# A change to a kernel

A Trainium2 kernel in raw Bass. Each change is traced through the code before it is run; then its result is given, and at the end why.

## The inputs

From the reference program:

~~~python
kernel_name = 'mk_adj_ffn_d2_adj_r2_e361f4'
~~~

The reference program's inputs, by name, type and shape:

~~~text
x: float32 [4096, 128]
adj: int32 [4096, 4096]
L0_gnn_Wq: float32 [128, 128]
L0_gnn_Wk: float32 [128, 128]
L0_ffn_ln_w: float32 [128]
L0_ffn_ln_b: float32 [128]
L0_ffn_W: float32 [128, 128]
L0_ffn_b: float32 [128]
L1_gnn_Wq: float32 [128, 128]
L1_gnn_bq: float32 [128]
L1_gnn_Wk: float32 [128, 128]
L1_gnn_bk: float32 [128]
L1_gnn_Wv: float32 [128, 128]
L1_gnn_bv: float32 [128]
L1_ffn_W1: float32 [128, 512]
L1_ffn_b1: float32 [512]
L1_ffn_Wg: float32 [512, 8]
L1_ffn_bg: float32 [8]
L1_ffn_Wd: float32 [8, 512, 128]
L1_ffn_bd: float32 [8, 128]
~~~

## The kernel

This version passes the check below. Parts that the changes do not touch are left out, as marked.

~~~python
from contextlib import ExitStack
import concourse.bass as bass
from concourse import mybir
F32 = mybir.dt.float32
F16 = mybir.dt.float16
BF16 = mybir.dt.bfloat16
I32 = mybir.dt.int32
ALU = mybir.AluOpType
ACT = mybir.ActivationFunctionType
AX = mybir.AxisListType
ds = bass.ds
P = 128
N = 4096
D = 128
T = N // P
# ... lines 16 to 21 stand in the diff
HID = 512
HC = HID // P
E = 8
KEEP_WARM = 40
LN_EPS = 1e-5
COS_EPS = 1e-4
X_PARTS = 4
UNIT = 64.0
# ... lines 30 to 32 left out
ROW = 2 * D + 4
TAG, GATE = 2 * D, 2 * D + 1
TILES = 40
GROUPS = TILES // TPC
# ... lines 37 to 42 stand in the diff
ROWS = {"last_row": D, "b_ffn": D, "bv1": D}
class Core:
    def __init__(self, nc, ctx, io):
        self.nc, self.ctx, self.io = nc, ctx, io
        self.spent = []
    def sb(self, name, shape, dt=F32, ctx=None):
        return (ctx or self.ctx).enter_context(self.nc.sbuf_tensor(name, shape, dt))
    def ps(self, name, shape, ctx):
        return ctx.enter_context(self.nc.psum_tensor(name, shape, F32))
    def sem(self, name, ctx):
        return ctx.enter_context(self.nc.semaphore(name))
# ... lines 54 to 96 left out
def invert_rows(k, s, pool, g):
    nc = k.nc
    var, padded = s["variance"][:, 0], s["variance"][:, 1]
# ... lines 100 to 111 left out
def normalise_a(k, adj, adj_in):
    nc, io = k.nc, k.io
    with ExitStack() as ctx:
        f = [k.sb(f"a_f{i}", [P, TPC, D], F32, ctx) for i in range(2)]
        f_t = [k.sb(f"a_f_t{i}", [P, TPC * P], F32, ctx) for i in range(2)]
        square = k.sb("a_square", [P, 2 * TPC, D], F32, ctx)
        unit = k.sb("a_unit", [P, 2 * TPC, D], F32, ctx)
        norm = k.sb("a_norm", [P, 4, 2 * TPC], F32, ctx)
        p_ft = k.ps("a_p_ft", [P, TPC * P], ctx)
        p_kq = [k.ps(f"a_p_kq{i}", [P, TPC, 2 * D], ctx) for i in range(2)]
        p_t = k.ps("a_p_t", [P, 2, TPC * P], ctx)
# ... lines 123 to 130 stand in the diff
        def _(sp):
            x = io["x"].rearrange("(t p) d -> p t d", p=P)
            for i in range(X_PARTS):
# ... lines 134 to 143 left out
        def _(dve):
# ... lines 145 to 157 left out
            def measure(g):
# ... lines 159 to 172 left out
            def scale(g, b):
# ... lines 174 to 187 left out
            def lows(g):
                dve.wait_ge(s["hi_ready"], g + 1)
                for w, lo, hi in ((0, k.mov_lo, k.mov_hi), (1, k.sta_lo, k.sta_hi)):
                    last = nc.vector.tensor_tensor(lo[:, ds(CHUNK * g, CHUNK)], p_t[:, w, :],
                                                   hi[:, ds(CHUNK * g, CHUNK)], ALU.subtract)
                last.then_inc(s["lo_ready"], 1)
# ... lines 194 to 282 left out
def attention(k, tag, adj, adj_in):
    nc = k.nc
    is_a = tag == "a_"
    RING = 4
# ... lines 287 to 291 left out
    with ExitStack() as ctx:
# ... lines 293 to 297 left out
        rows = k.sb(tag + "rows", [P, 4, TPC, D], F32, ctx)
# ... lines 299 to 304 left out
        x_stats = row_stats(k, tag, ctx)
# ... lines 306 to 320 left out
            def chunk(c, first):
                for q in range(CHUNKS):
                    m = CHUNKS * c + q
                    if first and q < ADJ:
                        continue
                    sp.wait_ge(s["masked"], 2 * (m - ADJ) + 2)
                    sp.dma_start(adj[q % ADJ][:], adj_dram[ds(m, 1)]).then_inc(adj_in[q % ADJ], 16)
# ... lines 328 to 376 left out
            def chunk(c, par):
                steps(c, par, 0)
                steps(c, par, 1)
                with pe.Fori(2, QUADS) as q:
                    steps(c, par, q)
# ... lines 382 to 391 left out
            def exps(f, st):
                act.wait_ge(s["s_ready"], 4 * f + st + 1)
                if exists(f - 1):
                    wait_split(act, f - 1, st)
                nc.scalar.activation(prob[st][:], p_s[st % 2][:], ACT.Exp,
                                     bias=0.0 if is_a else k.shift[:, 0:1],
                                     scale=1.0 / UNIT ** 2 if is_a else k.g_unit[:, 0:1]).then_inc(s["exp_ready"], 1)
# ... lines 399 to 405 left out
            def chunk(c, first):
                for q in range(QUADS):
                    f = QUADS * c + q
                    for st in range(4):
                        exps(f, st)
                        if st > 0:
                            highs(f, st - 1)
                        elif exists(f - 1):
                            highs(f - 1, 3)
                        if not is_a and not first and 4 * q + st == FINISH + 5:
                            elu(c - 1)
# ... lines 417 to 422 left out
            def lows(f):
                pool.wait_ge(s["hi_ready"], 4 * f + POOL_STEP + 1)
                wait_used(pool, f, POOL_STEP)
                nc.gpsimd.tensor_tensor(lo[POOL_STEP][:], prob[POOL_STEP][:], hi[POOL_STEP][:],
                                        ALU.subtract).then_inc(s["lo_pool_ready"], 1)
# ... lines 428 to 446 left out
            def chunk(c, first):
                for q in range(QUADS):
                    lows(QUADS * c + q)
                    if is_a:
                        split_weights(c, q)
                if not first:
                    invert_rows(k, x_stats, pool, c - 1)
# ... lines 454 to 456 left out
        def _(dve):
# ... lines 458 to 464 left out
            def lows(f, st):
                if st == POOL_STEP:
                    return
                dve.wait_ge(s["hi_ready"], 4 * f + st + 1)
                wait_used(dve, f, st)
                nc.vector.tensor_tensor(lo[st][:], prob[st][:], hi[st][:], ALU.subtract).then_inc(s["lo_ready"], 1)
# ... lines 471 to 547 left out
            def chunk(c, par):
# ... lines 549 to 569 left out
def prepare_weights(k):
    nc = k.nc
    with ExitStack() as ctx:
# ... lines 573 to 576 left out
        bound = k.sb("w_bound", [P, 2, HC], F32, ctx)
        own, every = (k.sb("w_" + n, [P, 4], F32, ctx) for n in ("own", "every"))
# ... lines 579 to 585 stand in the diff
        block = ctx.enter_context(nc.Block())
        LOADED = 16 * 4
        @block.vector
        def _(dve):
            dve.wait_ge(k.late_in, LOADED)
            nc.vector.tensor_scalar(scaled[:], k.w_ffn_t[:], k.lnw[:, 0:1], None, ALU.mult).then_inc(s["scaled"], 1)
            nc.vector.memset(k.bias_ffn[:], 0.0).then_inc(s["bias"], 1)
# ... lines 593 to 598 stand in the diff
            dve.wait_ge(s["bounds"], 2)
# ... lines 600 to 605 left out
            nc.vector.tensor_tensor(row[:, 0, :], p_bias[0:1, :], k.b_ffn[0:1, :], ALU.add).then_inc(s["bias"], 1)
# ... lines 607 to 613 left out
            nc.vector.tensor_tensor(row[:, 1, :], row[:, 0, :], k.bias_ffn[0:1, 0, :], ALU.subtract).then_inc(s["bias"], 1)
# ... lines 615 to 617 left out
            nc.vector.tensor_copy(k.bias_mid[:], row[:, 1, :]).then_inc(s["bias"], 1)
            dve.wait_ge(s["bias"], 5)
            nc.vector.tensor_tensor(row[:, 2, :], row[:, 1, :], k.bias_mid[:], ALU.subtract).then_inc(s["bias"], 1)
# ... lines 621 to 630 left out
            nc.vector.tensor_scalar(k.e_unit[:], every[:], 1e-15, 2.0 ** -14, ALU.max, ALU.mult).then_inc(s["e_scale"], 1)
# ... lines 632 to 655 left out
            nc.tensor.matmul(p_w[:], k.center[:], scaled[:], start=True, stop=True).then_inc(s["first"], 1)
            nc.tensor.matmul(p_bias[0:1, :], k.lnb[:], k.w_ffn_t[:], start=True, stop=True).then_inc(s["first"], 1)
            nc.tensor.matmul(p_qk[:], k.wq1[:], k.wk1[:], start=True, stop=True).then_inc(s["first"], 1)
            nc.tensor.matmul(p_bq[0:1, :], k.bq1[:], k.wk1[:], start=True, stop=True).then_inc(s["first"], 1)
# ... lines 660 to 668 left out
def recurrence(k, x_stats):
    nc = k.nc
# ... lines 671 to 694 stand in the diff
                sp.sem_clear(spent)
            rows = k.sorted.rearrange("(n p) w -> p n w", p=P)
# ... lines 697 to 702 left out
        def _(pe):
            def start(m):
# ... lines 705 to 707 left out
                nc.tensor.matmul(p_y[m % YB][:], k.ident[:], z_unit[m][:], start=True, stop=True).then_inc(s["y_ready"], 1)
            def turn(i, g, first):
# ... lines 710 to 717 stand in the diff
                    last = nc.tensor.transpose(p_t[g % TB][:, P * t:P * t + P], z_unit[g][:, D * t:D * t + D], k.ident[:])
                last.then_inc(s["t_ready"], 1)
# ... lines 720 to 739 left out
        def _(act):
            def tanhs(n, g):
                act.wait_ge(s["y_ready"], n + 1)
                nc.scalar.activation(tanh[g % R][:], p_y[g % YB][:], ACT.Tanh).then_inc(s["tanh_ready"], 1)
# ... lines 744 to 768 stand in the diff
        @block.vector
        def _(dve):
# ... lines 771 to 774 left out
            def add_tanh(n, g):
                dve.wait_ge(s["tanh_ready"], n + 1)
                nc.vector.scalar_tensor_tensor(h[g % R][:], tanh[g % R][:], 0.01, p_y[g % YB][:], ALU.mult, ALU.add)\
                    .then_inc(s["h_ready"], 1)
# ... lines 779 to 792 stand in the diff
                for g in range(G):
                    if first and g + 2 < G:
                        start(g + 2)
# ... lines 796 to 806 stand in the diff
                nc.vector.tensor_tensor(xr, xr, tiles(p_y[g % YB]), ALU.add).then_inc(s["h_ready"], 1)
                dve.wait_ge(s["h_ready"], ITEMS + g + 1)
# ... lines 809 to 833 stand in the diff
    RING = 3
    TARGET = 64.0
    with ExitStack() as ctx:
        f = [k.sb(f"n_f{i}", [P, TPC, D], F32, ctx) for i in range(RING)]
        f_t = [k.sb(f"n_f_t{i}", [P, TPC * P], F32, ctx) for i in range(RING)]
# ... lines 839 to 850 left out
        p_h = k.ps("n_p_h", [P, CHUNK], ctx)
# ... lines 852 to 859 left out
        def chunk(c):
            return slice(CHUNK * c, CHUNK * c + CHUNK)
# ... lines 862 to 865 left out
        def _(dve):
            def rows(i):
                if i >= RING:
                    dve.wait_ge(s["ft_ready"], i - RING + 1)
                    dve.wait_ge(s["rows_lo"], i - RING + 1)
                dve.wait_ge(x_stats["inverting"], 3 * i + 3)
# ... lines 872 to 877 stand in the diff
                    .then_inc(s["mov_lo"], 1)
            for i in range(RING):
# ... lines 880 to 893 left out
            rows(2)
            nc.vector.memset(band[:], 0.0).then_inc(s["preset"], 1)
# ... lines 896 to 904 stand in the diff
            nc.vector.tensor_scalar(f_sums[:], k.ones[:], f_sum[:, 0:1], None, ALU.mult).then_inc(s["sums_ready"], 1)
# ... lines 906 to 918 left out
        def _(pool):
# ... lines 920 to 932 stand in the diff
# ... lines 933 to 1011 left out
        unit = k.sb("m_unit", [P, TPC, D], F32, ctx)
# ... lines 1013 to 1022 left out
        def wide(eng):
            return eng.value_load(k.wide_scores[0:1, 0:1], min_val=0, max_val=1) > 0
# ... lines 1025 to 1099 left out
                    nc.vector.tensor_copy(unit[:, :, D - 1], top[:, 2, :]).then_inc(s["unit_ready"], 1)
# ... lines 1101 to 1107 left out
def choose_experts(k, order, routed):
    nc = k.nc
    with ExitStack() as ctx:
        pack = [k.sb(f"c_pack{i}", [P, TPC, ROW], F32, ctx) for i in range(CHUNKS)]
        f_hi, f_lo = ([k.sb(f"c_f_{n}{i}", [P, TPC * P], F16, ctx) for i in range(2)] for n in ("hi", "lo"))
# ... lines 1113 to 1122 stand in the diff
        tall = k.sb("c_tall", [P, E, T], F32, ctx)
# ... lines 1124 to 1126 left out
        past_n = k.sb("c_past_n", [P, TILES, E], F32, ctx)
# ... lines 1128 to 1137 stand in the diff
        @block.tensor
        def _(pe):
            def turn_rows(c):
                pe.wait_ge(s["f_ready"], c + 1)
                if c > 1:
                    pe.wait_ge(s["ft_lo"], c - 1)
                for t in range(TPC):
                    last = nc.tensor.transpose(p_ft[c % 2][:, P * t:P * t + P], pack[c][:, t, 0:D], k.ident[:])
                last.then_inc(s["ft_ready"], 1)
            def hidden(c):
# ... lines 1148 to 1153 stand in the diff
                    nc.tensor.matmul(p_h[h][:], w_hi, hi, start=True, stop=False)
                    nc.tensor.matmul(p_h[h][:], w_hi, lo, start=False, stop=False)
                    nc.tensor.matmul(p_h[h][:], w_lo, hi, start=False, stop=True).then_inc(s["h_ready"], 1)
# ... lines 1157 to 1167 stand in the diff
                if c > 0:
                    pe.wait_ge(s["taken"], c + 1)
# ... lines 1170 to 1176 left out
                last.then_inc(s["rank_ready"], 1)
# ... lines 1178 to 1191 stand in the diff
        @block.scalar
        def _(act):
            def front(c):
                act.wait_ge(s["ft_ready"], c + 1)
# ... lines 1196 to 1224 stand in the diff
                return a.unsqueeze(2).broadcast_to([P, TPC, E])
            def rows(c):
                for t in range(TPC):
                    last = normalised(k, pack[c][:, t, 0:D], c, t)
                last.then_inc(s["f_ready"], 1)
            def rows_low(c):
                dve.wait_ge(s["ft_hi"], c + 1)
                if c > 1:
                    dve.wait_ge(s["h_ready"], HC * (c - 1))
# ... lines 1234 to 1253 stand in the diff
            def places(c):
                dve.wait_ge(s["rank_ready"], c + 1)
# ... lines 1256 to 1259 left out
                nc.vector.tensor_tensor(taken[:], taken[:], p_rank[:, TPC, :], ALU.add).then_inc(s["taken"], 1)
                nc.vector.tensor_tensor(place[:, 1], place[:, 0], one_hot[c % 2][:], ALU.mult).then_inc(s["placed"], 1)
# ... lines 1262 to 1277 stand in the diff
                nc.vector.tensor_scalar(line[:, 0, :], k.kth[:], float(P), None, ALU.mult).then_inc(s["placed"], 1)
                dve.wait_ge(s["placed"], 3 * CHUNKS + 2)
# ... lines 1280 to 1282 left out
                nc.vector.tensor_reduce(count[:, 1, :], tall[:], AX.X, ALU.add).then_inc(s["placed"], 1)
# ... lines 1284 to 1287 left out
                nc.vector.tensor_reduce(count[:, 2, :], prefix[:], AX.X, ALU.add).then_inc(s["placed"], 1)
# ... lines 1289 to 1292 left out
                nc.vector.tensor_reduce(line[:, 1, :], past_e[:], AX.X, ALU.add).then_inc(s["placed"], 1)
# ... lines 1294 to 1296 left out
                nc.vector.tensor_reduce(line[:, 2, :], past_n[:], AX.X, ALU.add).then_inc(s["placed"], 1)
# ... lines 1298 to 1301 left out
                nc.vector.scalar_tensor_tensor(line[:, 4, :], line[:, 2, :], -float(P), line[:, 3, :], ALU.mult,
                                               ALU.add).then_inc(s["placed"], 1)
# ... lines 1304 to 1347 stand in the diff
        got = [k.sb(f"e_got{i}", [P, TPC, ROW], F32, ctx) for i in range(RING)]
        f_hi, f_lo = ([k.sb(f"e_f_{n}{i}", [P, TPC * P], F16, ctx) for i in range(2)] for n in ("hi", "lo"))
# ... lines 1350 to 1356 stand in the diff
        names = ("ft_ready", "ft_hi", "ft_lo", "h_ready", "gelu_ready", "hi_ready", "lo_ready", "y_ready", "done")
        s = {n: k.sem("e_" + n, ctx) for n in names}
# ... lines 1359 to 1371 left out
        def _(pe):
            def turn_rows(q):
                pe.wait_ge(got_in[q % RING], 16 * TPC * (q // RING + 1))
                if q > 1:
                    pe.wait_ge(s["ft_lo"], q - 1)
                for t in range(TPC):
                    last = nc.tensor.transpose(p_ft[q % 2][:, P * t:P * t + P], got[q % RING][:, t, 0:D], k.ident[:])
                last.then_inc(s["ft_ready"], 1)
# ... lines 1380 to 1388 left out
                    nc.tensor.matmul(p_h[h][:], w_lo, hi, start=False, stop=True).then_inc(s["h_ready"], 1)
            def products(q):
                own = [ds(pe.value_load(order[0:1, j:j + 1], min_val=0, max_val=(E - 1) * D), D)
# ... lines 1392 to 1416 left out
            def front(q):
                act.wait_ge(s["ft_ready"], q + 1)
                if q > 1:
                    act.wait_ge(s["h_ready"], HC * (q - 1))
                nc.scalar.copy(f_hi[q % 2][:], p_ft[q % 2][:]).then_inc(s["ft_hi"], 1)
            def gelu(q, h):
                act.wait_ge(s["h_ready"], HC * q + h + 1)
                if q > 0:
                    act.wait_ge(s["lo_ready"], HC * (q - 1) + h + 1)
                nc.scalar.activation(hid[h][:], p_h[h][:], ACT.Gelu, bias=k.b1[:, h:h + 1],
                                     scale=k.e_unit[:, 3:4]).then_inc(s["gelu_ready"], 1)
# ... lines 1428 to 1453 left out
        def _(dve):
            def rows_low(q):
                dve.wait_ge(s["ft_hi"], q + 1)
                if q > 1:
                    dve.wait_ge(s["h_ready"], HC * (q - 1))
                nc.vector.tensor_tensor(f_lo[q % 2][:], p_ft[q % 2][:], f_hi[q % 2][:], ALU.subtract).then_inc(s["ft_lo"], 1)
            def lows(q, h):
                dve.wait_ge(s["hi_ready"], HC * q + h + 1)
                nc.vector.scalar_tensor_tensor(hid_lo[q % 2][:, h, :], hid[h][:], k.e_scale[:, 0:1], hid_hi[q % 2][:, h, :],
                                               ALU.mult, ALU.subtract).then_inc(s["lo_ready"], 1)
            def finish(q):
                par, rows = q % 2, got[q % RING]
# ... lines 1466 to 1497 left out
def experts(k):
# ... lines 1499 to 1505 stand in the diff
        k.x = k.sb("x_rows", [P, T, D])
        k.row_hi, k.row_lo = (k.sb(n, [P, T, D], F16) for n in ("row_hi", "row_lo"))
        k.mov_hi, k.mov_lo = (k.sb(n, [P, N], F16) for n in ("mov_hi", "mov_lo"))
        k.sta_hi, k.sta_lo = (k.sb(n, [P, N], F16) for n in ("sta_hi", "sta_lo"))
        k.x_stats = k.sb("x_stats", [P, T // 2, 6])
# ... lines 1511 to 1513 left out
        k.rows = k.sb("rows", [1, sum(ROWS.values())])
# ... lines 1515 to 1517 left out
        k.ident, k.wkq_t, k.center, k.unaug, k.unaug_t = (packed[n] for n in ("ident", "wkq_t", "center", "unaug", "unaug_t"))
        k.w_ffn_t, k.wq1, k.wk1, k.wv1_t, k.w1 = (packed[n] for n in ("w_ffn_t", "wq1", "wk1", "wv1_t", "w1"))
        k.lnw, k.lnb, k.bq1, k.b1, k.wg, k.bg = (packed[n] for n in ("lnw", "lnb", "bq1", "b1", "wg", "bg"))
        k.last_row, k.b_ffn, k.bv1 = (packed[n] for n in ("last_row", "b_ffn", "bv1"))
        k.ranks = packed["ranks"].rearrange("p (t e) -> p t e", e=E)
        k.wv_aug = k.sb("wv_aug", [P, D + 1])
        k.ones = k.sb("ones", [P, P])
# ... lines 1525 to 1527 left out
        k.minus_half, k.eps, k.eps_sum, k.inv_d = (k.sb(n, [P, TPC]) for n in ("minus_half", "eps", "eps_sum", "inv_d"))
# ... lines 1529 to 1535 left out
        k.wide_scores = k.sb("wide_scores", [P, 1], I32)
        k.w1_hi, k.w1_lo = (k.sb(n, [P, HID], F16) for n in ("w1_hi", "w1_lo"))
# ... lines 1538 to 1543 stand in the diff
        k.kth = k.sb("kth", [P, TILES])
        k.upto = k.sb("upto", [P, E, E])
        k.region = k.sb("region", [P, E])
        k.sorted = nc.dram_tensor("sorted_rows", (E * REGION + P, ROW), F32, kind="Internal").ap()
        k.e_unit, k.e_scale, k.e_back = (k.sb(n, [P, w]) for n, w in (("e_unit", 4), ("e_scale", 4), ("e_back", 2)))
# ... lines 1549 to 1558 left out
        with ExitStack() as span:
            x_stats = row_stats(k, "rx_", span)
# ... lines 1561 to 1566 left out
def kernel(**inputs):
# ... lines 1568 to 1575 left out
    parts = {
# ... lines 1577 to 1586 left out
    early, late, rows = (np.concatenate([parts[n] for n in names], axis=1) for names in (EARLY, LATE, ROWS))
# ... lines 1588 to 1602 left out
~~~

## The check

Each version is built for the chip and then run in the instruction-level simulator with its race detector on. The run must end, and the outputs must be finite and agree with the reference within bounds. A version can fail by a data race, a semaphore race, a deadlock, NaN or inf, wrong values, a read of memory that it has not written, or a refusal by the build. The simulator fills memory that was never written with NaN and refuses most reads of bytes that still belong to an earlier tile.

## Change 1, to the kernel above

~~~diff
--- before.py
+++ after.py
@@ -16,6 +16,7 @@
 CHUNK = 512
 CHUNKS = N // CHUNK
 TPC = CHUNK // P
+WIDE = 32
 STEPS = T // 2
 ADJ = 4
 STEPS_KERNEL = 30
@@ -37,6 +38,7 @@
 NOWHERE = 2.0 * N
 GOT = 5
 BLANKS = 8
+EARLY_ROOTS = 5
 EARLY = {"ident": D, "wkq_t": 2 * D}
 LATE = {"center": D, "unaug": D + 1, "unaug_t": D, "w_ffn_t": D, "wq1": D, "wk1": D, "wv1_t": D, "w1": HID, "lnw": 1,
         "lnb": 1, "bq1": 1, "b1": HC, "wg": HC * E, "bg": TPC * E, "ranks": TPC * E}
@@ -123,8 +125,8 @@
         names = ("f_ready", "rows_hi", "rows_lo", "ft_ready", "ft_copied", "kq_ready", "squared", "rooted", "clamped",
                  "inverted", "unit_ready", "t_ready", "hi_ready", "lo_ready")
         s = k.once("a_", names, ctx)
-        x_in = [k.sem(f"x_in{i}", ctx) for i in range(X_PARTS)]
-        early_in, preset = k.sem("early_in", ctx), k.sem("preset", ctx)
+        x_in = [k.sem(f"x_in{i}", k.ctx) for i in range(X_PARTS)]
+        early_in, preset = k.sem("early_in", k.ctx), k.sem("preset", k.ctx)
         x_stats = row_stats(k, "ax_", ctx)
         block = ctx.enter_context(nc.Block())
         @block.sync
@@ -579,7 +581,7 @@
         p_w, p_bias, p_qk, p_bq, p_m, p_v, p_b = (k.ps("w_p_" + n, [P, D], ctx)
                                                   for n in ("w", "bias", "qk", "bq", "m", "v", "b"))
         names = ("scaled", "bias", "qk", "first", "second", "squared", "columns", "rooted", "bounds", "owned",
-                 "all_ready", "e_scale")
+                 "all_ready", "e_scale", "wide")
         s = k.once("w_", names, ctx)
         wd = k.wd[:].rearrange("p c e d -> p (c e d)")
         wg = k.wg[:]
@@ -593,6 +595,10 @@
             nc.vector.tensor_reduce(own[:, 2:3], wg, AX.X, ALU.max, apply_absolute_value=True).then_inc(s["owned"], 1)
             nc.vector.tensor_reduce(own[:, 3:4], k.w1[:], AX.X, ALU.max, apply_absolute_value=True).then_inc(s["owned"], 1)
             nc.vector.tensor_scalar(bound[:, 1, :], k.b1[:], -1.0, None, ALU.mult).then_inc(s["bounds"], 1)
+            nc.vector.memset(k.wg_wide[:], 0.0).then_inc(s["wide"], 1)
+            nc.vector.tensor_reduce(k.fold[:], k.ident.rearrange("p (h e) -> p e h", e=WIDE), AX.X, ALU.add)
+            dve.wait_ge(s["wide"], 1)
+            nc.vector.tensor_copy(k.wg_wide[:, :, 0:E], wg.rearrange("p (h e) -> p h e", e=E))
             nc.vector.tensor_reduce(own[:, 1:2], wd, AX.X, ALU.max, apply_absolute_value=True).then_inc(s["owned"], 1)
             dve.wait_ge(s["bounds"], 1)
             nc.vector.tensor_tensor(bound[:, 1, :], bound[:, 1, :], k.b1[:], ALU.max).then_inc(s["bounds"], 1)
@@ -671,24 +677,28 @@
     G = T // TPC
     ITEMS = G * STEPS_KERNEL
     YB, TB = 4, 2
-    DVE_TILES, POOL_TILES = (2, 3) * (G // 2), (1,) * G
-    act_groups = [g for g in range(G) if DVE_TILES[g] + POOL_TILES[g] < TPC]
+    DVE_TILES, POOL_TILES = (3, 2), 1
+    PAIRS = G // 2
     UNIT_LAG, LEAVE_LAG = 4, 6
     with ExitStack() as ctx:
         def ring(name, n):
             return [k.sb(f"r_{name}{g}", [P, TPC * D], F32, ctx) for g in range(n)]
         R = 4
         tanh, h, z_t, z, z_unit = ring("tanh", R), ring("h", R), ring("z_t", R), ring("z", G), ring("z_unit", G)
-        parts = [k.sb(f"r_parts{g}", [P, TPC // 2, 6], F32, ctx) for g in range(G)]
-        stat = [k.sb(f"r_stat{g}", [P, 2, TPC], F32, ctx) for g in range(G)]
+        parts = [k.sb(f"r_parts{m}", [P, TPC, 6], F32, ctx) for m in range(PAIRS)]
+        stat = [k.sb(f"r_stat{m}", [P, 2, 2 * TPC], F32, ctx) for m in range(PAIRS)]
+        minus_half = k.sb("r_minus_half", [P, 2 * TPC], F32, ctx)
+        eps_sum = k.sb("r_eps_sum", [P, 2 * TPC], F32, ctx)
         p_y = [k.ps(f"r_p_y{i}", [P, TPC * D], ctx) for i in range(YB)]
         p_t = [k.ps(f"r_p_t{i}", [P, TPC * P], ctx) for i in range(TB)]
         names = ("start_ready", "y_ready", "tanh_ready", "h_ready", "z_ready", "measured", "padded", "rstd_ready",
-                 "unit_ready", "unit_act_ready", "unit_pool_ready", "t_ready", "zt_ready")
+                 "unit_ready", "unit_pool_ready", "unit_act_ready", "t_ready", "zt_ready", "preset")
         s = {n: k.sem("r_" + n, ctx) for n in names}
         block = ctx.enter_context(nc.Block())
         def tiles(a):
             return a[:].rearrange("p (t d) -> p t d", t=TPC)
+        def root(g, first, last):
+            return stat[g // 2][:, 1, TPC * (g % 2) + first:TPC * (g % 2) + last]
         @block.sync
         def _(sp):
             for spent in k.spent:
@@ -710,8 +720,8 @@
                 n = G * i + g
                 pe.wait_ge(s["unit_ready"], n + 1)
                 pe.wait_ge(s["unit_pool_ready"], n + 1)
-                if g in act_groups:
-                    pe.wait_ge(s["unit_act_ready"], len(act_groups) * i + act_groups.index(g) + 1)
+                if g % 2:
+                    pe.wait_ge(s["unit_act_ready"], PAIRS * i + g // 2 + 1)
                 if not (first and g < TB):
                     pe.wait_ge(s["zt_ready"], n - TB + 1)
                 for t in range(TPC):
@@ -744,25 +754,27 @@
             def silus(n, g):
                 act.wait_ge(s["h_ready"], n + 1)
                 nc.scalar.activation(z[g][:], h[g % R][:], ACT.Silu).then_inc(s["z_ready"], 1)
-            def unit(n, g):
-                if g not in act_groups:
-                    return
-                act.wait_ge(s["rstd_ready"], n + 1)
-                for t in range(DVE_TILES[g] + POOL_TILES[g], TPC):
-                    last = nc.scalar.activation(z_unit[g][:, D * t:D * t + D], z[g][:, D * t:D * t + D], ACT.Copy,
-                                                scale=stat[g][:, 1, t:t + 1])
-                last.then_inc(s["unit_act_ready"], 1)
             def leave(n, g):
                 act.wait_ge(s["t_ready"], n + 1)
                 nc.scalar.copy(z_t[g % R][:], p_t[g % TB][:]).then_inc(s["zt_ready"], 1)
-            stages = ((0, tanhs), (1, silus), (UNIT_LAG, unit), (LEAVE_LAG, leave))
+            def unit(i, m):
+                g = m % G
+                if g % 2:
+                    act.wait_ge(s["rstd_ready"], PAIRS * i + m // 2 + 1)
+                    nc.scalar.activation(z_unit[g][:, D * 3:D * 4], z[g][:, D * 3:D * 4], ACT.Copy, scale=root(g, 3, 4))\
+                        .then_inc(s["unit_act_ready"], 1)
+            stages = ((0, tanhs), (1, silus), (LEAVE_LAG, leave))
             def step(i, first):
                 for g in range(G):
                     for lag, stage in stages:
+                        if lag == LEAVE_LAG and not (first and g < UNIT_LAG):
+                            unit(i, g - UNIT_LAG)
                         if not (first and g < lag):
                             stage(G * i + g - lag, (g - lag) % G)
             peeled(act, STEPS_KERNEL, step)
             for n in range(ITEMS, ITEMS + LEAVE_LAG):
+                if n - UNIT_LAG < ITEMS:
+                    unit(STEPS_KERNEL, n - ITEMS - UNIT_LAG)
                 for lag, stage in stages:
                     if n - lag < ITEMS:
                         stage(n - lag, (n - lag) % G)
@@ -779,14 +791,18 @@
             def measure(n, g):
                 dve.wait_ge(s["z_ready"], n + 1)
                 for i in range(TPC // 2):
-                    last = nc.vector.bn_stats(parts[g][:, i, :], tiles(z[g])[:, 2 * i:2 * i + 2, :].rearrange("p t d -> p d t"))
+                    last = nc.vector.bn_stats(parts[g // 2][:, TPC // 2 * (g % 2) + i, :], tiles(z[g])[:, 2 * i:2 * i + 2, :].rearrange("p t d -> p d t"))
                 last.then_inc(s["measured"], 1)
-            def unit(n, g):
-                dve.wait_ge(s["rstd_ready"], n + 1)
-                own = DVE_TILES[g]
+            def unit(i, m):
+                g = m % G
+                own = DVE_TILES[g % 2]
+                dve.wait_ge(s["rstd_ready"], PAIRS * i + m // 2 + 1)
                 nc.vector.tensor_tensor(tiles(z_unit[g])[:, 0:own, :], tiles(z[g])[:, 0:own, :],
-                                        stat[g][:, 1, 0:own].unsqueeze(2).broadcast_to([P, own, D]), ALU.mult).then_inc(s["unit_ready"], 1)
-            stages = ((0, add_tanh), (1, measure), (UNIT_LAG, unit))
+                                        root(g, 0, own).unsqueeze(2).broadcast_to([P, own, D]),
+                                        ALU.mult).then_inc(s["unit_ready"], 1)
+            nc.vector.memset(minus_half[:], -0.5)
+            nc.vector.memset(eps_sum[:], LN_EPS * D).then_inc(s["preset"], 1)
+            stages = ((0, add_tanh), (1, measure))
             for g in range(2):
                 start(g)
             def step(i, first):
@@ -796,11 +812,14 @@
                     for lag, stage in stages:
                         if not (first and g < lag):
                             stage(G * i + g - lag, (g - lag) % G)
+                    if not (first and g < UNIT_LAG):
+                        unit(i, g - UNIT_LAG)
             peeled(dve, STEPS_KERNEL, step)
             for n in range(ITEMS, ITEMS + UNIT_LAG):
                 for lag, stage in stages:
                     if n - lag < ITEMS:
                         stage(n - lag, (n - lag) % G)
+                unit(STEPS_KERNEL, n - ITEMS - UNIT_LAG)
             for g in range(G):
                 dve.wait_ge(s["y_ready"], ITEMS + g + 1)
                 xr = k.x[:, TPC * g:TPC * g + TPC, :]
@@ -809,25 +828,27 @@
                 measure_rows(k, x_stats, g)
         @block.gpsimd
         def _(pool):
-            def rstds(n, g):
-                pool.wait_ge(s["measured"], n + 1)
-                nc.gpsimd.tensor_tensor(stat[g][:, 0, :].rearrange("p (a b) -> p a b", b=2), parts[g][:, :, 2:6:3],
-                                        k.eps_sum[:].rearrange("p (a b) -> p a b", b=2), ALU.add).then_inc(s["padded"], 1)
+            def rstds(i, m):
+                n = PAIRS * i + m
+                pool.wait_ge(s["measured"], 2 * n + 2)
+                nc.gpsimd.tensor_tensor(stat[m][:, 0, :].rearrange("p (a b) -> p a b", b=2), parts[m][:, :, 2:6:3],
+                                        eps_sum[:].rearrange("p (a b) -> p a b", b=2), ALU.add).then_inc(s["padded"], 1)
                 pool.wait_ge(s["padded"], n + 1)
-                nc.gpsimd.tensor_tensor(stat[g][:, 1, :], stat[g][:, 0, :], k.minus_half[:], ALU.pow)\
+                nc.gpsimd.tensor_tensor(stat[m][:, 1, :], stat[m][:, 0, :], minus_half[:], ALU.pow)\
                     .then_inc(s["rstd_ready"], 1)
-            def unit(n, g):
-                pool.wait_ge(s["rstd_ready"], n + 1)
-                own = slice(DVE_TILES[g], DVE_TILES[g] + POOL_TILES[g])
-                nc.gpsimd.tensor_tensor(tiles(z_unit[g])[:, own, :], tiles(z[g])[:, own, :],
-                                        stat[g][:, 1, own].unsqueeze(2).broadcast_to([P, POOL_TILES[g], D]),
-                                        ALU.mult).then_inc(s["unit_pool_ready"], 1)
+            def unit(m):
+                for g in (2 * m, 2 * m + 1):
+                    t = DVE_TILES[g % 2]
+                    nc.gpsimd.tensor_tensor(z_unit[g][:, D * t:D * t + D], z[g][:, D * t:D * t + D],
+                                            root(g, t, t + 1).broadcast_to([P, D]), ALU.mult).then_inc(s["unit_pool_ready"], 1)
+            pool.wait_ge(s["preset"], 1)
             def step(i, first):
-                for g in range(G):
-                    rstds(G * i + g, g)
-                    unit(G * i + g, g)
+                for m in range(PAIRS):
+                    rstds(i, m)
+                    pool.wait_ge(s["rstd_ready"], PAIRS * i + m + 1)
+                    unit(m)
             peeled(pool, STEPS_KERNEL, step)
-            for g in range(G):
+            for g in range(EARLY_ROOTS):
                 invert_rows(k, x_stats, pool, g)
 def normalise_b(k, x_stats, adj, adj_in):
     nc = k.nc
@@ -872,6 +893,13 @@
                 for t in range(TPC):
                     last = normalised(k, f[i % RING][:, t, 0:D - 1], i, t, D - 1)
                 last.then_inc(s["f_ready"], 1)
+            def lows(i):
+                dve.wait_ge(s["sta_hi"], i + 1)
+                nc.vector.tensor_tensor(k.sta_lo[:, chunk(i)], f_t[i % RING][:], k.sta_hi[:, chunk(i)], ALU.subtract)\
+                    .then_inc(s["sta_lo"], 1)
+                dve.wait_ge(s["rows_hi"], i + 1)
+                nc.vector.tensor_tensor(k.row_lo[:, TPC * i:TPC * i + TPC, 0:D - 1], f[i % RING][:, :, 0:D - 1],
+                                        k.row_hi[:, TPC * i:TPC * i + TPC, 0:D - 1], ALU.subtract).then_inc(s["rows_lo"], 1)
             def queries_low(i):
                 dve.wait_ge(s["mov_hi"], i + 1)
                 nc.vector.tensor_tensor(k.mov_lo[:, chunk(i)], p_q[i % 2][:], k.mov_hi[:, chunk(i)], ALU.subtract)\
@@ -896,9 +924,10 @@
             dve.wait_ge(s["preset"], 3)
             nc.vector.memset(band[:, CHUNKS:CHUNKS + 1], 1.0).then_inc(s["preset"], 1)
             for i in range(CHUNKS):
-                queries_low(i)
+                lows(i)
                 if i + RING < CHUNKS:
                     rows(i + RING)
+                queries_low(i)
             dve.wait_ge(s["sum_ready"], 1)
             nc.vector.tensor_copy(f_sum[:], p_sum[:]).then_inc(s["sums_ready"], 1)
             dve.wait_ge(s["sums_ready"], 1)
@@ -920,13 +949,8 @@
             nc.gpsimd.tensor_copy(center[:], k.center[:]).then_inc(s["preset"], 1)
             pool.wait_ge(s["scaling"], 1)
             nc.gpsimd.tensor_tensor(bound[:, 1:2], bound[:, 0:1], k.minus_half[:, 0:1], ALU.pow).then_inc(s["rooted"], 1)
-            for i in range(CHUNKS):
-                pool.wait_ge(s["rows_hi"], i + 1)
-                nc.gpsimd.tensor_tensor(k.row_lo[:, TPC * i:TPC * i + TPC, 0:D - 1], f[i % RING][:, :, 0:D - 1],
-                                        k.row_hi[:, TPC * i:TPC * i + TPC, 0:D - 1], ALU.subtract).then_inc(s["rows_lo"], 1)
-                pool.wait_ge(s["sta_hi"], i + 1)
-                nc.gpsimd.tensor_tensor(k.sta_lo[:, chunk(i)], f_t[i % RING][:], k.sta_hi[:, chunk(i)], ALU.subtract)\
-                    .then_inc(s["sta_lo"], 1)
+            for g in range(EARLY_ROOTS, CHUNKS):
+                invert_rows(k, x_stats, pool, g)
         @block.scalar
         def _(act):
             nc.scalar.activation(m_square[:], k.m_aug[:, 0:D], ACT.Square, accum_out=m_length[:, 0:1]).then_inc(s["m_measured"], 1)
@@ -1113,10 +1137,10 @@
         hid = [k.sb(f"c_hid{i}", [P, HC, CHUNK], F32, ctx) for i in range(2)]
         logit = k.sb("c_logit", [P, TPC, E], F32, ctx)
         shifted = [k.sb(f"c_shifted{i}", [P, TPC, E], F32, ctx) for i in range(2)]
-        expo = k.sb("c_expo", [P, TPC, E], F32, ctx)
+        half, expo = (k.sb("c_" + n, [P, TPC, E], F32, ctx) for n in ("half", "expo"))
         chosen = k.sb("c_chosen", [P, 3, TPC, E], F32, ctx)
         one_hot = [k.sb(f"c_one_hot{i}", [P, TPC, E], BF16, ctx) for i in range(2)]
-        red = k.sb("c_red", [P, 5, TPC], F32, ctx)
+        red = k.sb("c_red", [P, 6, TPC], F32, ctx)
         place = k.sb("c_place", [P, 2, TPC, E], F32, ctx)
         to_row = [k.sb(f"c_to_row{i}", [P, TPC], I32, ctx) for i in range(CHUNKS)]
         taken = k.sb("c_taken", [P, E], F32, ctx)
@@ -1128,10 +1152,12 @@
         line = k.sb("c_line", [P, 5, TILES], F32, ctx)
         p_ft = [k.ps(f"c_p_ft{i}", [P, TPC * P], ctx) for i in range(2)]
         p_h = [k.ps(f"c_p_h{i}", [P, CHUNK], ctx) for i in range(HC)]
-        p_l = k.ps("c_p_l", [P, TPC, E], ctx)
-        p_rank = k.ps("c_p_rank", [P, TPC + 1, E], ctx)
-        names = ("f_ready", "ft_ready", "ft_hi", "ft_lo", "h_ready", "gelu_ready", "l_ready", "logits", "shifts", "exps",
-                 "choices", "chosen", "placed", "weighed", "x_copied", "rank_ready", "to_row", "taken")
+        l_t = [k.sb(f"c_l_t{i}", [P, TPC * P], F32, ctx) for i in range(2)]
+        p_lt = k.ps("c_p_lt", [P, TPC * P], ctx)
+        p_small = k.ps("c_p_small", [P, 2 * TPC + 1, E], ctx)
+        p_l, p_rank = p_small[:, 0:TPC, :], p_small[:, TPC:2 * TPC + 1, :]
+        names = ("f_ready", "ft_ready", "ft_hi", "ft_lo", "h_ready", "gelu_ready", "lt_ready", "lt_kept", "l_ready", "logits", "shifts", "tanhs",
+                 "choices", "chosen", "placed", "weighed", "x_copied", "padded", "rank_ready", "to_row", "gated", "taken")
         s = {n: k.sem("c_" + n, ctx) for n in names}
         sent = k.landed["c_sent"][0]
         block = ctx.enter_context(nc.Block())
@@ -1148,6 +1174,8 @@
                 pe.wait_ge(s["ft_lo"], c + 1)
                 hi, lo = f_hi[c % 2][:], f_lo[c % 2][:]
                 for h in range(HC):
+                    if h == 3 and c > 1:
+                        ranks(c - 2)
                     if c > 0:
                         pe.wait_ge(s["gelu_ready"], HC * (c - 1) + h + 1)
                     w_hi, w_lo = (w[:, P * h:P * h + P] for w in (k.w1_hi, k.w1_lo))
@@ -1157,11 +1185,18 @@
             def logits(c):
                 pe.wait_ge(s["gelu_ready"], HC * (c + 1))
                 if c > 0:
+                    pe.wait_ge(s["lt_kept"], c)
+                for h in range(HC):
+                    last = nc.tensor.matmul(p_lt[WIDE * h:WIDE * h + WIDE, :], k.wg_wide[:, h, :], hid[c % 2][:, h, :],
+                                            start=True, stop=True)
+                last.then_inc(s["lt_ready"], 1)
+            def logit_rows(c):
+                pe.wait_ge(s["lt_kept"], c + 1)
+                if c > 0:
                     pe.wait_ge(s["logits"], c)
+                    pe.wait_ge(s["taken"], c + 1)
                 for t in range(TPC):
-                    for h in range(HC):
-                        last = nc.tensor.matmul(p_l[:, t, :], hid[c % 2][:, h, P * t:P * t + P], k.wg[:, E * h:E * h + E],
-                                                start=(h == 0), stop=(h == HC - 1))
+                    last = nc.tensor.matmul(p_l[:, t, :], l_t[c % 2][:, P * t:P * t + P], k.fold[:, 0:E], start=True, stop=True)
                 last.then_inc(s["l_ready"], 1)
             def ranks(c):
                 pe.wait_ge(s["choices"], c + 1)
@@ -1178,14 +1213,16 @@
             turn_rows(0)
             turn_rows(1)
             hidden(0)
+            turn_rows(2)
             for c in range(CHUNKS):
-                if c + 2 < CHUNKS:
-                    turn_rows(c + 2)
                 if c + 1 < CHUNKS:
                     hidden(c + 1)
+                else:
+                    ranks(c - 1)
                 logits(c)
-                if c > 0:
-                    ranks(c - 1)
+                if c + 3 < CHUNKS:
+                    turn_rows(c + 3)
+                logit_rows(c)
             ranks(CHUNKS - 1)
             for n in range(KEEP_WARM):
                 nc.tensor.matmul(p_h[n % HC][:], k.w1_hi[:, 0:P], f_hi[1][:], start=True, stop=True)
@@ -1196,29 +1233,45 @@
                 if c > 1:
                     act.wait_ge(s["h_ready"], HC * (c - 1))
                 nc.scalar.copy(f_hi[c % 2][:], p_ft[c % 2][:]).then_inc(s["ft_hi"], 1)
-            def gelus(c):
-                for h in range(HC):
-                    act.wait_ge(s["h_ready"], HC * c + h + 1)
-                    if c > 1:
-                        act.wait_ge(s["l_ready"], c - 1)
-                    nc.scalar.activation(hid[c % 2][:, h, :], p_h[h][:], ACT.Gelu, bias=k.b1[:, h:h + 1],
-                                         scale=k.e_unit[:, 3:4]).then_inc(s["gelu_ready"], 1)
-            def exps(c):
+            def gelu(c, h):
+                act.wait_ge(s["h_ready"], HC * c + h + 1)
+                if c > 1:
+                    act.wait_ge(s["lt_ready"], c - 1)
+                nc.scalar.activation(hid[c % 2][:, h, :], p_h[h][:], ACT.Gelu, bias=k.b1[:, h:h + 1],
+                                     scale=k.e_unit[:, 3:4]).then_inc(s["gelu_ready"], 1)
+            def keep(c):
+                act.wait_ge(s["lt_ready"], c + 1)
+                if c > 1:
+                    act.wait_ge(s["l_ready"], c - 1)
+                nc.scalar.copy(l_t[c % 2][:], p_lt[:]).then_inc(s["lt_kept"], 1)
+            def half_tanh(c):
                 act.wait_ge(s["shifts"], c + 1)
                 if c > 0:
-                    act.wait_ge(s["weighed"], 2 * c - 1)
-                nc.scalar.activation(expo[:], shifted[c % 2][:], ACT.Exp).then_inc(s["exps"], 1)
+                    act.wait_ge(s["weighed"], 5 * c - 4)
+                nc.scalar.activation(half[:], shifted[c % 2][:], ACT.Tanh, scale=0.5).then_inc(s["tanhs"], 1)
+            def copy_x(c):
+                nc.scalar.copy(pack[c][:, :, TAG], k.tags[:, TPC * c:TPC * c + TPC])
+                nc.scalar.copy(pack[c][:, :, D:2 * D], k.x[:, TPC * c:TPC * c + TPC, :]).then_inc(s["x_copied"], 1)
+            nc.scalar.activation(half[:, 0, 0:1], k.ones[:, 0:1], ACT.Gelu)
+            copy_x(0)
             front(0)
             front(1)
-            gelus(0)
-            for c in range(CHUNKS):
+            for h in range(HC):
+                gelu(0, h)
+            front(2)
+            copy_x(1)
+            for c in range(CHUNKS + 1):
+                for h in range(HC):
+                    if c + 1 < CHUNKS:
+                        gelu(c + 1, h)
+                    if h == 1 and c > 0:
+                        half_tanh(c - 1)
+                if c < CHUNKS:
+                    keep(c)
+                if c + 3 < CHUNKS:
+                    front(c + 3)
                 if c + 2 < CHUNKS:
-                    front(c + 2)
-                if c + 1 < CHUNKS:
-                    gelus(c + 1)
-                if c > 0:
-                    exps(c - 1)
-            exps(CHUNKS - 1)
+                    copy_x(c + 2)
         @block.vector
         def _(dve):
             def wide(a):
@@ -1234,20 +1287,20 @@
                 nc.vector.tensor_tensor(f_lo[c % 2][:], p_ft[c % 2][:], f_hi[c % 2][:], ALU.subtract).then_inc(s["ft_lo"], 1)
             def choose(c):
                 dve.wait_ge(s["l_ready"], c + 1)
-                nc.vector.tensor_tensor(logit[:].rearrange("p t e -> p (t e)"), p_l[:].rearrange("p t e -> p (t e)"),
+                nc.vector.tensor_tensor(logit[:].rearrange("p t e -> p (t e)"), p_l.rearrange("p t e -> p (t e)"),
                                         k.bg, ALU.add).then_inc(s["logits"], 1)
                 dve.wait_ge(s["logits"], c + 1)
                 nc.vector.tensor_reduce(red[:, 0, :], logit[:], AX.X, ALU.max).then_inc(s["chosen"], 1)
-                dve.wait_ge(s["chosen"], 4 * c + 1)
+                dve.wait_ge(s["chosen"], 3 * c + 1)
                 if c > 1:
-                    dve.wait_ge(s["exps"], c - 1)
+                    dve.wait_ge(s["tanhs"], c - 1)
                 nc.vector.tensor_tensor(shifted[c % 2][:], logit[:], wide(red[:, 0, :]), ALU.subtract).then_inc(s["shifts"], 1)
-                nc.vector.tensor_tensor(chosen[:, 0], logit[:], wide(red[:, 0, :]), ALU.is_equal).then_inc(s["chosen"], 1)
-                dve.wait_ge(s["chosen"], 4 * c + 2)
-                nc.vector.tensor_tensor(chosen[:, 1], chosen[:, 0], k.ranks[:], ALU.mult).then_inc(s["chosen"], 1)
-                dve.wait_ge(s["chosen"], 4 * c + 3)
+                dve.wait_ge(s["shifts"], c + 1)
+                nc.vector.scalar_tensor_tensor(chosen[:, 1], shifted[c % 2][:], 0.0, k.ranks[:], ALU.is_equal, ALU.mult)\
+                    .then_inc(s["chosen"], 1)
+                dve.wait_ge(s["chosen"], 3 * c + 2)
                 nc.vector.tensor_reduce(red[:, 1, :], chosen[:, 1], AX.X, ALU.max).then_inc(s["chosen"], 1)
-                dve.wait_ge(s["chosen"], 4 * c + 4)
+                dve.wait_ge(s["chosen"], 3 * c + 3)
                 if c > 1:
                     dve.wait_ge(s["rank_ready"], c - 1)
                 nc.vector.tensor_tensor(one_hot[c % 2][:], chosen[:, 1], wide(red[:, 1, :]), ALU.is_equal).then_inc(s["choices"], 1)
@@ -1262,16 +1315,21 @@
                 dve.wait_ge(s["placed"], 3 * c + 2)
                 nc.vector.tensor_reduce(red[:, 4, :], place[:, 1], AX.X, ALU.add).then_inc(s["placed"], 1)
                 dve.wait_ge(s["placed"], 3 * c + 3)
-                nc.vector.tensor_copy(to_row[c][:], red[:, 4, :])
+                nc.vector.tensor_copy(to_row[c][:], red[:, 4, :]).then_inc(s["to_row"], 1)
             def weigh(c):
-                dve.wait_ge(s["exps"], c + 1)
+                dve.wait_ge(s["tanhs"], c + 1)
+                nc.vector.tensor_scalar(chosen[:, 2], half[:], -1.0, 1.0, ALU.mult, ALU.add).then_inc(s["weighed"], 1)
+                dve.wait_ge(s["weighed"], 5 * c + 1)
+                nc.vector.reciprocal(expo[:], chosen[:, 2]).then_inc(s["weighed"], 1)
+                dve.wait_ge(s["weighed"], 5 * c + 2)
                 nc.vector.tensor_reduce(red[:, 2, :], expo[:], AX.X, ALU.add).then_inc(s["weighed"], 1)
-                dve.wait_ge(s["weighed"], 2 * c + 1)
-                nc.vector.reciprocal(red[:, 3, :], red[:, 2, :]).then_inc(s["weighed"], 1)
-                dve.wait_ge(s["weighed"], 2 * c + 2)
-                nc.vector.tensor_copy(pack[c][:, :, TAG], k.tags[:, TPC * c:TPC * c + TPC])
+                dve.wait_ge(s["weighed"], 5 * c + 3)
+                nc.vector.tensor_scalar(red[:, 5, :], red[:, 2, :], 2.0, -float(E), ALU.mult, ALU.add).then_inc(s["weighed"], 1)
+                dve.wait_ge(s["weighed"], 5 * c + 4)
+                nc.vector.reciprocal(red[:, 3, :], red[:, 5, :]).then_inc(s["weighed"], 1)
+                dve.wait_ge(s["weighed"], 5 * c + 5)
                 nc.vector.tensor_scalar(pack[c][:, :, GATE], red[:, 3, :], k.e_back[:, 0:1], None, ALU.mult)\
-                    .then_inc(s["to_row"], 1)
+                    .then_inc(s["gated"], 1)
             def table():
                 dve.wait_ge(s["taken"], CHUNKS + 1)
                 nc.vector.tensor_tensor(count[:, 0, :], taken[:], k.region[:], ALU.subtract).then_inc(s["placed"], 1)
@@ -1304,44 +1362,41 @@
                 dve.wait_ge(s["placed"], 3 * CHUNKS + 12)
                 nc.vector.tensor_scalar(routed[:], line[:, 4, :], float(E * REGION), None, ALU.min)
             nc.vector.tensor_copy(taken[:], k.region[:]).then_inc(s["taken"], 1)
-            for c in range(3):
+            for c in range(4):
                 rows(c)
-            rows_low(0)
-            rows_low(1)
+                if 0 <= c - 1 < 2:
+                    rows_low(c - 1)
+            rows(4)
             for i in range(CHUNKS):
-                nc.vector.memset(pack[i][:, :, GATE + 1:ROW], 0.0)
+                last = nc.vector.memset(pack[i][:, :, GATE + 1:ROW], 0.0)
+            last.then_inc(s["padded"], 1)
+            rows_low(2)
+            rows(5)
             for c in range(CHUNKS):
-                if c + 2 < CHUNKS:
-                    rows_low(c + 2)
+                choose(c)
                 if c + 3 < CHUNKS:
-                    rows(c + 3)
-                choose(c)
-                if c > 0:
-                    places(c - 1)
-                    weigh(c - 1)
-            places(CHUNKS - 1)
+                    rows_low(c + 3)
+                weigh(c)
+                places(c)
+                if c + 6 < CHUNKS:
+                    rows(c + 6)
             table()
-            weigh(CHUNKS - 1)
         @block.gpsimd
         def _(pool):
-            def copy_x(c):
-                nc.gpsimd.tensor_copy(pack[c][:, :, D:2 * D], k.x[:, TPC * c:TPC * c + TPC, :]).then_inc(s["x_copied"], 1)
             def send(c):
                 pool.wait_ge(s["x_copied"], c + 1)
                 pool.wait_ge(s["f_ready"], c + 1)
+                pool.wait_ge(s["gated"], c + 1)
                 pool.wait_ge(s["to_row"], c + 1)
                 for t in range(TPC):
                     nc.gpsimd.indirect_dma_start(k.sorted, bass.IndirectOffsetOnAxis(to_row[c][:, t:t + 1], 0),
                                                  pack[c][:, t, :], None).then_inc(sent, 16)
             pool.wait_ge(k.blanked, 16 * BLANKS)
-            copy_x(0)
-            copy_x(1)
+            pool.wait_ge(s["padded"], 1)
             for c in range(CHUNKS):
-                if c + 2 < CHUNKS:
-                    copy_x(c + 2)
                 send(c)
             pool.wait_ge(sent, 16 * TPC * CHUNKS)
-def run_experts(k, order, routed):
+def run_experts(k, order, routed, to_row):
     nc = k.nc
     RING = GOT
     with ExitStack() as ctx:
@@ -1350,7 +1405,6 @@
         hid = [k.sb(f"e_hid{i}", [P, CHUNK], F32, ctx) for i in range(HC)]
         hid_hi, hid_lo = ([k.sb(f"e_hid_{n}{i}", [P, HC, CHUNK], F16, ctx) for i in range(2)] for n in ("hi", "lo"))
         done = [k.sb(f"e_done{i}", [P, TPC, D], F32, ctx) for i in range(2)]
-        to_row = [k.sb(f"e_to_row{i}", [P, TPC], I32, ctx) for i in range(2)]
         p_ft = [k.ps(f"e_p_ft{i}", [P, TPC * P], ctx) for i in range(2)]
         p_h = [k.ps(f"e_p_h{i}", [P, CHUNK], ctx) for i in range(HC)]
         p_y = [k.ps(f"e_p_y{i}", [P, TPC, D], ctx) for i in range(2)]
@@ -1499,7 +1553,7 @@
     with ExitStack() as span:
         order, routed = (k.sb("x_" + n, [P, TILES], I32, span) for n in ("order", "routed"))
         choose_experts(k, order, routed)
-        run_experts(k, order, routed)
+        run_experts(k, order, routed, k.to_row)
 def build(nc, io):
     with ExitStack() as ctx:
         k = Core(nc, ctx, io)
@@ -1538,6 +1592,9 @@
         k.wd = k.sb("wd_raw", [P, HC, E, D])
         k.wd_hi, k.wd_lo = (k.sb(n, [P, HC, E, D], F16) for n in ("wd_hi", "wd_lo"))
         k.bd = k.sb("bd_rows", [P, E * D])
+        k.wg_wide = k.sb("wg_wide", [P, HC, WIDE])
+        k.fold = k.sb("fold", [P, WIDE])
+        k.to_row = [k.sb(f"e_to_row{i}", [P, TPC], I32) for i in range(2)]
         k.blank = k.sb("blank", [P, ROW])
         k.tags = k.sb("tags", [P, T])
         k.before_row = k.sb("before_row", [P, P], BF16)
~~~

### Trace

1. Hunks in order.
- Constants: `WIDE = 32`, `EARLY_ROOTS = 5`.
- `normalise_a`: `x_in`, `early_in`, `preset` live in `k.ctx`.
- `prepare_weights`: semaphore `wide`, new buffers `k.wg_wide` [128,4,32] and `k.fold` [128,32].
- `recurrence`: `parts`/`stat` per pair, `rstd_ready` and `padded` per pair, tiles split (3,2)/1/rest, `preset`, pool tail roots only 5 groups.
- `normalise_b`: `lows` moves from Pool to Vector; Pool inverts groups 5 to 7.
- `choose_experts`: `p_lt`, `l_t`, `p_small` (holding `p_l` and `p_rank`), tanh in place of exp, new orders on all engines, semaphores `lt_ready`, `lt_kept`, `tanhs`, `padded`, `gated`; x and tag copies on ScalarE.
- `to_row` of `run_experts` becomes `k.to_row`.

2. `x_in` and companions: a longer life adds six live semaphores. Names `x_in0`, `early_in`, `preset` meet only prefixed ones (`r_preset`). The allocation of `once` is left out, so a total cannot be formed; nothing printed shares these numbers.

3. `k.wg_wide`: `memset ... then_inc(s["wide"], 1)`, then `dve.wait_ge(s["wide"], 1)`, then the copy of `wg` as [128,4,8] into columns 0:8. `late_in` is awaited first. `fold[p,e]` sums `ident[p,32h+e]` over h, giving 1 where p mod 32 = e. Readers stand in a later block, as with `routed`, also written without an increment at the end of its block.

4. Recurrence indices. `parts[g // 2][:, 2*(g%2)+i]` holds tiles 2i and 2i+1; the [128,4,2] view places them at 4(g%2)+2i+b, and `root` reads `TPC*(g%2)+first`. These agree. Even groups: Vector 0–2, Pool 3. Odd: Vector 0–1, Pool 2, ScalarE 3. Every tile has one writer.

5. Counts for negative m. At step i, slot 0: m=-4, g=4, wait `PAIRS*i - 2 + 1` = 4i-1. Pair 2 of step i-1 makes 4(i-1)+3 = 4i-1. m=-1 gives 4i, pair 3. In the first trip slot 4 gives m=0, value 1. In the tail n=240..243 gives m=-4..-1 with i=30, values 119,119,120,120. TensorE's `PAIRS * i + g // 2 + 1` for odd groups matches four ScalarE increments per step.

6. Could pairing deadlock? Group 0 needs measures 0 and 1; measure 1 is in Vector slot 2, the unit in slot 4. Group 6 needs measure 7 in slot 8; its unit is in slot 10. Pool waits `2 * n + 2`, which Vector reaches before any unit of that pair. On ScalarE's tail, `unit` precedes `silus(239)` at n=240, but there g=4 is even and nothing is issued. No cycle.

7. Could step i+1 overwrite `stat`, `parts` or `z_unit` too early? A new measurement of g needs `z_ready`, thus `h_ready`, `y_ready`, and through the transposes `unit_ready`, `unit_pool_ready` and, for odd g, `unit_act_ready` of step i. Pool waits for both groups of the pair before rewriting `stat`. `minus_half` and `eps_sum` precede `preset`, which Pool awaits.

8. `normalise_b`: `rows(5)` is called in trip i=2 and needs `inverting` 18, now from Pool after `rooted`. Does `scaling` depend on that? In the old code Pool made `rows_lo` after the same `scaling` wait, and `rows(3)` needed `rows_lo`, so `scaling` cannot depend on the loop reaching `rows(3)`. Groups 0–4 are inverted earlier and serve through trip 1. The variance buffers belong to `span`, common to both calls.

9. `lows(i)` waits `sta_hi` and `rows_hi`, then increments `sta_lo` and `rows_lo` as Pool did. `rows(i+3)` follows it, so its `rows_lo` wait i+1 is met. Moving `queries_low(i)` behind could only hang if chunk i's high parts required `mov_lo` i+1; ScalarE's and TensorE's lines are left out. Nothing printed makes them do so.

10. PSUM of `choose_experts`: `p_ft` 2, `p_h` 4, `p_lt` 1, `p_small` 1: eight banks. `p_small` is 9·8·4 = 288 bytes. `p_lt[32h:32h+32]` starts at 0, 32, 64, 96, which the Trainium skill (TensorE page) gives as legal column tiles; one 512-column fp32 matmul fills a bank. Each has `start=True` and writes its own quadrant, so no partial sum is lost.

11. `p_l` and `p_rank` now share a bank: can TensorE write one while Vector reads the other? The Trainium skill (PSUM page) makes any such overlap an error even on disjoint columns. `ranks(c)` waits `choices` c+1, after `choose(c)` read `p_l`; the next `p_l` read needs `logit_rows(c+1)`, issued later on TensorE. `logit_rows(c)` waits `logits` c and `taken` c+1. `taken` begins at 1, and `places(c-1)` brings it to c+1 with its `p_rank[:, TPC, :]` read. The part of `places` above it is left out but earlier on the in-order Vector queue; the printed line after it reads only `place` and `one_hot`. The accesses alternate. `ranks` is not interleaved with `p_l` writes, so cleared bits hurt no group.

12. Deadlock, first trips. TensorE: turns 0,1, hidden 0, turn 2 (`ft_lo` 1), hidden 1, logits 0, turn 3, logit_rows 0 (`lt_kept` 1). ScalarE: front 0,1, gelu 0, front 2, gelu 1, keep 0, front 3. Vector: rows_low 0,1, `rows_low(2)` (`ft_hi` 3, `h_ready` 4), choose 0, `rows_low(3)` (`ft_hi` 4), weigh 0. `half_tanh(0)` comes after gelu(2,1), needing `h_ready` 10 from hidden(2), whose `ft_lo` 3 is already there. `ranks(0)` stands before h=3 and needs `choices` 1, which is met. `logit_rows(1)` needs `taken` 2 from `places(0)`, which needs that `ranks(0)`.

13. Middle and last. c=4: hidden(5) needs `ft_lo` 6, given by `rows_low(5)` in Vector trip 2; `ranks(3)` needs `choices` 4 and, by the printed guard, `taken` 4 from `places(2)`. c=7: `ranks(6)`, logits 7 (`lt_kept` 7), logit_rows 7 (`taken` 8). `half_tanh(7)` waits `weighed` 31; `weigh(6)` reaches 35. All end.

14. Reuse: gelu(c) waits `lt_ready` c-1, so hid's reader two chunks back is done. `keep(c)` waits `l_ready` c-1; `logits(c)` waits `lt_kept` c. `half_tanh(c)` waits 5c-4, the first `weighed` of chunk c-1, which is the reader of `half`. `shifted` waits `tanhs` c-1. Each closes.

15. Values: with t = tanh(s/2), exp(s) = 2/(1-t) - 1, so the sum is 2Σ - 8 as coded. Since s ≤ 0, 1-t lies in 1..2: no division by zero. `shifted == 0` is the old equality with the maximum. `fold` sums l_t rows 32h+e over h, the old logits apart from rounding.

16. Sending: the tag copy precedes the x copy on ScalarE's FIFO queue, and `x_copied` covers both; `padded`, `f_ready`, `gated`, `to_row` cover the rest. `gated` follows the write of GATE. No field lacks a writer.

17. Space: 640 bytes are added for `wg_wide` and `fold`, plus about 4.2 KiB in `choose_experts`; the total cannot be formed.

18. No fault is found. The riskiest new access is the bank shared by `p_l` and `p_rank`, closed by `pe.wait_ge(s["taken"], c + 1)` and the `choices` wait. Residual doubt lies in the unprinted parts of `normalise_b` and in space. A pass is expected.

Verdict before the run: it passes the check (chance of passing: 77 in 100).

### Result

The version passed the check. It also gave the right result on a Trainium2 chip.

## Why change 1 passed

A near version failed with a data race:

~~~text
PsumBankConflict: PSUM bank conflict (core 0): PE WRITE(c_p_small) and the earlier DVE READ(c_p_small) both use PSUM bank 7, partitions 0-31, and nothing orders them: the earlier instruction is DVE instruction #2012 and engine PE is only synchronized with DVE instructions through #2003.
Prior Instruction I-9080 : DVE TensorTensor wait:S[c_placed]>=1 out=[dt.float32@c_taken_set:[[8, 128], [1, 8]]] in=[dt.float32@c_taken_set:[[8, 128], [1, 8]], dt.float32@c_p_small_set+64:[[72, 128], [1, 8]]] op=AluOpType.add  update:S[c_taken]++1
[cut]
~~~

From that version to this one:

~~~diff
--- before.py
+++ after.py
@@ -126,6 +126,6 @@
                  "inverted", "unit_ready", "t_ready", "hi_ready", "lo_ready")
         s = k.once("a_", names, ctx)
-        x_in = [k.sem(f"x_in{i}", ctx) for i in range(X_PARTS)]
-        early_in, preset = k.sem("early_in", ctx), k.sem("preset", ctx)
+        x_in = [k.sem(f"x_in{i}", k.ctx) for i in range(X_PARTS)]
+        early_in, preset = k.sem("early_in", k.ctx), k.sem("preset", k.ctx)
         x_stats = row_stats(k, "ax_", ctx)
         block = ctx.enter_context(nc.Block())
@@ -1195,4 +1195,5 @@
                 if c > 0:
                     pe.wait_ge(s["logits"], c)
+                    pe.wait_ge(s["taken"], c + 1)
                 for t in range(TPC):
                     last = nc.tensor.matmul(p_l[:, t, :], l_t[c % 2][:, P * t:P * t + P], k.fold[:, 0:E], start=True, stop=True)
@@ -1396,5 +1397,5 @@
                 send(c)
             pool.wait_ge(sent, 16 * TPC * CHUNKS)
-def run_experts(k, order, routed):
+def run_experts(k, order, routed, to_row):
     nc = k.nc
     RING = GOT
@@ -1405,5 +1406,4 @@
         hid_hi, hid_lo = ([k.sb(f"e_hid_{n}{i}", [P, HC, CHUNK], F16, ctx) for i in range(2)] for n in ("hi", "lo"))
         done = [k.sb(f"e_done{i}", [P, TPC, D], F32, ctx) for i in range(2)]
-        to_row = [k.sb(f"e_to_row{i}", [P, TPC], I32, ctx) for i in range(2)]
         p_ft = [k.ps(f"e_p_ft{i}", [P, TPC * P], ctx) for i in range(2)]
         p_h = [k.ps(f"e_p_h{i}", [P, CHUNK], ctx) for i in range(HC)]
@@ -1554,5 +1554,5 @@
         order, routed = (k.sb("x_" + n, [P, TILES], I32, span) for n in ("order", "routed"))
         choose_experts(k, order, routed)
-        run_experts(k, order, routed)
+        run_experts(k, order, routed, k.to_row)
 def build(nc, io):
     with ExitStack() as ctx:
@@ -1595,4 +1595,5 @@
         k.wg_wide = k.sb("wg_wide", [P, HC, WIDE])
         k.fold = k.sb("fold", [P, WIDE])
+        k.to_row = [k.sb(f"e_to_row{i}", [P, TPC], I32) for i in range(2)]
         k.blank = k.sb("blank", [P, ROW])
         k.tags = k.sb("tags", [P, T])
~~~

The riskiest place is `p_small`, one PSUM tile that now holds both `p_l` and `p_rank`. TensorE writes `p_l` in `logit_rows(c)` while Vector reads `p_rank` in `places(c-1)`. The Trainium skill's PSUM page states the deciding rule: two engines on one bank and quadrant collide even at disjoint columns, so order must be kept by bank.

`pe.wait_ge(s["taken"], c + 1)` keeps it. `taken` gets 1 from the initial copy and one more from each `places`, so c+1 means that `places(c-1)` has finished its add from `p_rank[:, TPC, :]`. In the other direction, `ranks(c)` waits `choices` c+1, which follows Vector's read of `p_l` in `choose(c)`.

The near version lacks that wait in `logit_rows`. Its message names a PE write to `c_p_small` against the earlier DVE add that reads `c_p_small_set+64` and increments `c_taken`. Offset 64 fits: `p_rank` begins at element 32 and row `TPC` adds 32. `pe.wait_ge(s["logits"], c)` orders the earlier read of `p_l` in `choose(c-1)`, but not the later read of `p_rank` in `places(c-1)`. In the kernel before the change, `p_l` and `p_rank` were separate PSUM tensors, so a write of one did not meet a read of the other.

The near version differs in other lines too, but only this wait concerns the named pair.

The trace in hindsight. The forecast was right. Step 11 decided it: it named the shared bank, the collision rule and the `taken` wait. Step 8's argument about `scaling` holds: in the old code a `scaling` that depended on `rows(3)` would have hung, and `rows(5)` stands two trips after `rows(3)` on the same Vector queue, so `scaling` cannot depend on it either. The other recounts hold: 4i-1 and 4i in step 5, 31 against 35 in step 13, 288 bytes in step 10. Step 9 rested on left-out ScalarE and TensorE lines and step 17 on an unformed space total; step 2 left the semaphore allocation open. The pass settles these for the build and simulator, and the reported chip result was also right.

To carry over. When a change packs two PSUM tensors into one bank, check that every TensorE write to either part waits for the other engine's last read of both parts, since disjoint columns do not prevent a collision.
